# A change to a kernel

A Trainium2 kernel in raw Bass. Each change is traced through the code before it is run; then its result is given, and at the end why.

## The inputs

From the reference program:

~~~python
kernel_name = 'mk_gnn_ffn_d2_gnn_r32_93c08c'
~~~

The reference program's inputs, by name, type and shape:

~~~text
x: float32 [3125, 256]
src: int32 [50000]
dst: int32 [50000]
edge_attr_3: float32 [50000, 3]
L0_gnn_Wp1: float32 [256, 256]
L0_gnn_bp1: float32 [256]
L0_gnn_Wm1: float32 [256, 512]
L0_gnn_bm1: float32 [256]
L0_gnn_Wm2: float32 [256, 512]
L0_gnn_bm2: float32 [256]
L0_gnn_Wm3: float32 [256, 512]
L0_gnn_bm3: float32 [256]
L0_gnn_ln2_g: float32 [256]
L0_gnn_ln2_b: float32 [256]
L0_gnn_ln3_g: float32 [256]
L0_gnn_ln3_b: float32 [256]
L0_ffn_Wg: float32 [256, 8]
L0_ffn_bg: float32 [8]
L0_ffn_W1: float32 [8, 256, 1024]
L0_ffn_b1: float32 [8, 1024]
L0_ffn_W2: float32 [8, 1024, 256]
L0_ffn_b2: float32 [8, 256]
L1_gnn_W: float32 [256, 256]
L1_gnn_a_src: float32 [8, 32]
L1_gnn_a_dst: float32 [8, 32]
L1_gnn_edge_W: float32 [256, 3]
L1_gnn_edge_b: float32 [256]
L1_gnn_bias: float32 [256]
L1_ffn_gate_w: float32 [256, 16]
L1_ffn_gate_b: float32 [16]
L1_ffn_w1: float32 [16, 256, 512]
L1_ffn_w2: float32 [16, 256, 512]
L1_ffn_w3: float32 [16, 512, 256]
~~~

## The kernel

This version passes the check below. Parts that the changes do not touch are left out, as marked.

~~~python
from contextlib import ExitStack, contextmanager
import concourse.bass as bass
from concourse import mybir
ALU = mybir.AluOpType
ACT = mybir.ActivationFunctionType
AX = mybir.AxisListType
F32 = mybir.dt.float32
BF16 = mybir.dt.bfloat16
I32 = mybir.dt.int32
U32 = mybir.dt.uint32
P = 128
N = 3125
NB = 25
NPAD = P * NB
E = 50000
EC = 392
EPAD = P * EC
D = 256
# ... lines 19 to 30 left out
        self.sem, self.base, self.made = sem, 16, 0
    def at(self, n):
        return self.base + n
class Chain:
    def __init__(self, eng, sem, at=0):
        self.eng, self.sem, self.n = eng, sem, at
    def mark(self, ins):
        self.n = self.n + 1
        ins.then_inc(self.sem, 1)
    def sync(self):
        self.eng.wait_ge(self.sem, self.n)
    def link(self, ins):
        self.mark(ins)
        self.sync()
# ... lines 45 to 51 left out
        self.nc, self.ctx = nc, ctx
# ... lines 53 to 57 left out
    def sem(self, name):
        handle = self.stage_ctx.enter_context(self.nc.semaphore(name))
        self.stage_sems.append(handle)
        return handle
# ... lines 62 to 68 left out
    def sb(self, name, shape, dt=F32, ctx=None):
        return (ctx or self.ctx).enter_context(self.nc.sbuf_tensor("sb_" + name, shape, dt))
# ... lines 71 to 80 left out
    g.cur = g.sb("cur", [P, NB, D])
    g.new = g.sb("new", [P, NB, D])
    g.stats = g.sb("stats", [P, NB, 6])
    g.moments = g.sb("moments", [P, NB, 2])
    g.src_at = g.sb("src_at", [P, EC + 14], I32)
# ... lines 86 to 88 left out
    g.before = g.sb("before", [P, 1])
# ... lines 90 to 92 left out
    g.keep_neg = g.sb("keep_neg", [P, EC])
    g.cont_neg = g.sb("cont_neg", [P, P])
@staged
def constants(g):
    nc = g.nc
    g.ident = g.sb("ident", [P, P])
# ... lines 99 to 101 left out
    g.ones = g.sb("ones", [P, P])
    g.onesb = g.sb("onesb", [P, P], BF16)
    g.node_base = g.sb("node_base", [P, P])
    g.ramp = g.sb("ramp", [P, P])
# ... lines 106 to 108 left out
    g.first_node = g.sb("first_node", [P, 1])
    g.head_of = g.sb("head_of", [H, D + H])
    g.tiles = Tiles(g)
    zero_done, tri_done, ramp_done = g.sem("zero_done"), g.sem("tri_done"), g.sem("ramp_done")
    with nc.Block() as block:
        @block.gpsimd
        def _(pool):
            pool.memset(g.ident[:], 0.0).then_inc(zero_done, 1)
# ... lines 117 to 157 left out
class LayerWeights:
    FIRST = "L0_gnn_Wp1"
# ... lines 160 to 165 left out
        g.w, g.row, g.wide = {}, {}, {}
# ... lines 167 to 173 left out
        for n, (matrix, bias) in self.gates.items():
# ... lines 175 to 188 left out
        for at in range(0, self.PLANES, 32):
# ... lines 190 to 221 left out
        for n, (matrix, bias) in self.gates.items():
# ... lines 223 to 260 left out
class EdgeCount:
    U = 7
# ... lines 263 to 265 left out
        sb = lambda n, s, d=F32: g.sb(tag + "_" + n, s, d, ctx)
# ... lines 267 to 275 left out
        self.ch = ch = Chain(dve, self.chain)
# ... lines 277 to 282 left out
    def hot(self, dve, n):
        U, h = self.U, n % 2
# ... lines 285 to 287 left out
        dve.tensor_tensor(self.hot_a[:, h, :, :], self.part_b[:, cols].unsqueeze(2).broadcast_to([P, U, P]),
                          self.g.rampb[:].unsqueeze(1).broadcast_to([P, U, P]), ALU.is_equal).then_inc(self.hot_done, 1)
        dve.tensor_tensor(self.hot_b[:, h, :, :], self.col_b[:, cols].unsqueeze(2).broadcast_to([P, U, NB]),
                          self.g.rampb[:, 0:NB].unsqueeze(1).broadcast_to([P, U, NB]),
                          ALU.is_equal).then_inc(self.hot_done, 1)
# ... lines 293 to 301 left out
    def range(self, dve, ps):
        ch, g = self.ch, self.g
        dve.wait_ge(self.counted, 1)
        ch.link(dve.tensor_copy(self.count[:], ps[:, 0:NB]))
        ch.link(dve.tensor_tensor_scan(self.upto[:], g.ones[:, 0:NB], self.count[:], 0.0, ALU.mult, ALU.add))
        dve.tensor_copy(self.row_sum[:], self.upto[:, NB - 1:NB]).then_inc(self.ranged, 1)
    def offsets(self, dve, ps):
        ch, g = self.ch, self.g
# ... lines 310 to 312 left out
class NodeCount:
    U = 7
# ... lines 315 to 317 left out
        sb = lambda n, s, d=F32: g.sb("node_count_" + n, s, d, ctx)
        self.part, self.col, self.col_b = sb("part", [P, EC]), sb("col", [P, EC]), sb("col_b", [P, EC], BF16)
        self.step, self.hot = sb("step", [P, 2, self.U, P], BF16), sb("hot", [P, 2, self.U, NB], BF16)
        self.sums, self.count, self.upto = sb("sums", [P, NB]), sb("count", [P, NB]), g.upto
        self.row_sum, self.tmp = sb("row_sum", [P, 1]), sb("tmp", [P, NB])
        sem = lambda n: g.sem("node_count_" + n)
# ... lines 324 to 327 left out
        self.ch = ch = Chain(dve, self.chain)
        dst = self.g.edge_rows[:, :, DST]
        floor_div(ch, dve, self.part[:], dst, NB, self.col[:])
        ch.link(dve.scalar_tensor_tensor(out=self.col[:], in0=self.part[:], scalar=-float(NB), in1=dst,
                                         op0=ALU.mult, op1=ALU.add))
        ch.mark(dve.tensor_copy(self.col_b[:], self.col[:]))
        dve.tensor_scalar(self.part[:], self.part[:], -1.0, 0.5, ALU.mult, ALU.add).then_inc(self.split_done, 1)
    def steps(self, act, n):
        U = self.U
# ... lines 337 to 340 left out
        for u in range(U):
            last = act.activation(self.step[:, n % 2, u, :], self.g.ramp[:], ACT.Sign,
                                  bias=self.part[:, U * n + u:U * n + u + 1], scale=1.0)
        last.then_inc(self.stepped, 1)
    def hots(self, dve, n):
        U = self.U
# ... lines 347 to 350 left out
        dve.tensor_tensor(self.hot[:, n % 2, :, :], self.col_b[:, U * n:U * (n + 1)].unsqueeze(2).broadcast_to([P, U, NB]),
                          self.g.rampb[:, 0:NB].unsqueeze(1).broadcast_to([P, U, NB]),
                          ALU.is_equal).then_inc(self.hot_done, 1)
    def add_up(self, pe, ps):
        U, g = self.U, self.g
# ... lines 356 to 369 left out
    def range(self, dve, ps):
        ch, g = self.ch, self.g
        dve.wait_ge(self.counted, 1)
        ch.link(dve.tensor_copy(self.count[:], ps[:, NB:2 * NB]))
        ch.mark(dve.tensor_scalar(g.has_edge[:], self.count[:], 0.0, None, ALU.is_gt))
        ch.link(dve.tensor_tensor_scan(self.upto[:], g.ones[:, 0:NB], self.count[:], 0.0, ALU.mult, ALU.add))
        dve.tensor_copy(self.row_sum[:], self.upto[:, NB - 1:NB]).then_inc(self.ranged, 1)
    def offsets(self, dve, ps):
        ch, g = self.ch, self.g
# ... lines 379 to 382 left out
class Tiles:
# ... lines 384 to 393 left out
        self.index, self.block, self.window = g.sb("tile_index", [P, 4]), g.sb("tile_blocks", [P, 4]), g.sb("tile_window", [P, 4], I32)
# ... lines 395 to 397 left out
        self.windows = g.dram("edge_windows", [EC, WINDOW])
# ... lines 399 to 417 left out
    def windows_act(self, act):
# ... lines 419 to 424 left out
        act.dma_start(self.ends[0:self.QUART, :], self.upto[P - 1:P - 1 + P * (NB - 1):P].rearrange("(a n) -> a n", a=1)
                      .broadcast_to([self.QUART, NB - 1]), allow_slow_non_contiguous=True).then_inc(self.ends_loaded, 16)
# ... lines 427 to 434 left out
        act.dma_start(self.windows[0:1, 5 * P:5 * P + 1], self.minus[:]).then_inc(self.windows_stored, 16)
# ... lines 436 to 447 left out
        ch = Chain(dve, self.encode_split)
# ... lines 449 to 455 left out
        self.ch = part
    def windows_dve(self, dve):
        g, ch, q = self.g, self.ch, slice(0, self.QUART)
        dve.wait_ge(self.ends_loaded, 16)
        floor_div(ch, dve, self.ends[q, :], self.ends[q, :], P, self.ends_tmp[q, :])
        ch.link(dve.scalar_tensor_tensor(out=self.ends[q, :], in0=self.ends[q, :], scalar=1.0, in1=g.ramp[q, 0:NB - 1],
                                         op0=ALU.add, op1=ALU.add))
        ch.link(dve.tensor_tensor(self.past[q], self.index[q, :].unsqueeze(2).broadcast_to([self.QUART, 4, NB - 1]),
                                  self.ends[q, :].unsqueeze(1).broadcast_to([self.QUART, 4, NB - 1]), ALU.is_ge))
        ch.link(dve.tensor_reduce(self.block[q, :], self.past[q], AX.X, ALU.add))
        dve.tensor_copy(self.block_i[q, :], self.block[q, :]).then_inc(self.indexed, 1)
        dve.tensor_tensor(self.window[q, :], self.index[q, :], self.block[q, :], ALU.subtract).then_inc(self.window_chosen, 1)
        ch.link(dve.tensor_scalar(self.node[:], g.ramp[:, 0:NB], g.first_node[:, 0:1], None, ALU.add))
        ch.link(dve.tensor_scalar(self.pos[:], g.upto[:], -1.0, None, ALU.add))
        floor_div(ch, dve, self.pos[:], self.pos[:], P, self.pos_tmp[:])
        ch.link(dve.scalar_tensor_tensor(out=self.pos[:], in0=self.pos[:], scalar=float(P), in1=self.node[:],
                                         op0=ALU.mult, op1=ALU.add))
        dve.tensor_scalar(g.sum_row[:], self.pos[:], 0.0, None, ALU.max)
    def windows_pool(self, pool):
# ... lines 475 to 478 left out
        for k in range(4):
            pool.indirect_dma_start(out=g.edge_window[q, k, :], out_offset=None, in_=self.windows,
                                    in_offset=bass.IndirectOffsetOnAxis(ap=self.window[q, k:k + 1], axis=0))\
                .then_inc(self.q.sem, 16)
    def begin_tables(self, ctx):
        g = self.g
        sb = lambda n, s, d=F32: g.sb("tiles_" + n, s, d, ctx)
        self.first_node, self.within, self.local = sb("first_node", [P, 4]), sb("within", [P, 4, P]), sb("local", [P, 4, P])
# ... lines 487 to 493 stand in the diff
        self.turned, self.taken, self.stored = g.sem("tiles_turned"), g.sem("tiles_taken"), g.sem("tables_stored")
    def tables_dve(self, dve):
        g, q, n = self.g, slice(0, self.QUART), self.QUART
        ch = self.ch = Chain(dve, self.chain)
        W = g.edge_window
        dst, before = W[q, :, 0:P], W[q, :, 5 * P]
        dve.wait_ge(self.q.sem, self.q.at(64))
        ch.link(dve.tensor_scalar(self.first_node[q], self.block[q], float(P), None, ALU.mult))
        ch.link(dve.tensor_tensor(self.local[q], dst, self.first_node[q].unsqueeze(2).broadcast_to([n, 4, P]), ALU.subtract))
        ch.link(dve.tensor_scalar(self.within[q], self.local[q], 0.0, None, ALU.is_ge))
        ch.link(dve.scalar_tensor_tensor(out=self.within[q], in0=self.local[q], scalar=float(P), in1=self.within[q],
                                         op0=ALU.is_lt, op1=ALU.mult))
        ch.link(dve.scalar_tensor_tensor(out=self.local[q], in0=self.local[q], scalar=1.0, in1=self.within[q],
# ... lines 507 to 512 left out
        ch.link(dve.tensor_tensor(self.comes[q], W[q, :, 0], before, ALU.is_equal))
        ch.mark(dve.tensor_tensor(self.comes[q], self.comes[q], self.within[q, :, 0], ALU.mult))
        ch.link(dve.tensor_tensor(self.one[q], self.local[q, :, 0], self.local[q, :, P - 1], ALU.is_equal))
# ... lines 516 to 522 left out
        dve.tensor_tensor(self.goes_wide[q], g.ones[q].unsqueeze(1).broadcast_to([n, 4, P]),
                          self.goes[q].unsqueeze(2).broadcast_to([n, 4, P]), ALU.mult).then_inc(self.goes_ready, 1)
    def attr_dve(self, dve, step):
        g, q, ch = self.g, slice(0, self.QUART), self.ch
# ... lines 527 to 543 left out
    def tables_pe(self, pe):
        g, n = self.g, self.QUART
        out = lambda k: self.ps[:, n * k:n * (k + 1)]
        pe.wait_ge(self.local_ready, 1)
        for k in range(4):
            end = pe.transpose(out(k), g.edge_window[0:n, k, P:2 * P], g.ident[0:n, 0:n])
        end.then_inc(self.turned, 1)
        pe.wait_ge(self.taken, 1)
        for k in range(4):
            end = pe.transpose(out(k), self.local[0:n, k, :], g.ident[0:n, 0:n])
        end.then_inc(self.turned, 1)
        pe.wait_ge(self.goes_ready, 1)
        pe.wait_ge(self.taken, 2)
        for k in range(4):
            end = pe.matmul(out(k), self.goes_wide[0:n, k, :], g.ident[0:n, 0:n], start=True, stop=True)
        end.then_inc(self.turned, 1)
# ... lines 560 to 570 left out
def prologue(g, src, dst, attr, x, w, weights_ctx, table):
    nc = g.nc
    weights = g.weights = LayerWeights(g, w)
# ... lines 574 to 579 left out
    R = 5
# ... lines 581 to 586 left out
    with ExitStack() as ctx:
        sb = lambda n, s, d=F32: g.sb(n, s, d, ctx)
        rows = g.edge_rows
        weights.allocate_bias(ctx)
        with ExitStack() as load_ctx:
# ... lines 592 to 598 left out
            with nc.Block() as block:
# ... lines 600 to 633 left out
                def _(pool):
                    pool.memset(weights.by_head[:], 0.0)
                    pool.memset(weights.bias_planes[:], 0.0)
                    pool.memset(weights.first_bias[:], 0.0).then_inc(bias_filled, 1)
# ... lines 638 to 648 left out
                def _(pe):
                    pe.wait_ge(steps_ready, 1)
                    pe.matmul(ps_steps[:, 0:1], g.ones[:], steps_down[:], start=True, stop=True).then_inc(steps_added, 1)
# ... lines 652 to 678 left out
def place_edges(g, ctx):
# ... lines 680 to 683 left out
    U = 8
    ROUNDS = EC // U
    sb = lambda n, s, d=F32: g.sb(n, s, d, ctx)
# ... lines 687 to 704 left out
    hot_ready = g.sem("hot_slots_ready")
# ... lines 706 to 709 left out
    with nc.Block() as block:
        @block.tensor
        def _(pe):
            unsorted = pe.value_load(g.unsorted[0:1, 0:1], min_val=0, max_val=1)
            with pe.If(unsorted > 0):
                counting.add_up(pe, ps_count)
                pe.wait_ge(start_ready, 1)
                pe.matmul(ps_seen[:, 0:NB], g.ident[:], start[:], start=True, stop=True).then_inc(seen_ready, 1)
                def step(c, k, last=False):
                    hot, hot_col = hot_a[:, k, :], hot_b[:, k, :]
                    pe.wait_ge(turned_copied, c + 1)
                    pe.transpose(ps_hotT[:, k % 2, 0:P], hot, g.identb[:]).then_inc(turned, 1)
# ... lines 722 to 733 left out
                with pe.Fori(0, ROUNDS) as i:
                    pe.wait_ge(hot_ready, 2 * i + 2)
# ... lines 736 to 756 left out
        def _(dve):
            unsorted = dve.value_load(g.unsorted[0:1, 0:1], min_val=0, max_val=1)
            with dve.If(unsorted > 0):
# ... lines 760 to 768 left out
                with dve.Fori(0, ROUNDS) as i:
                    dve.wait_ge(seen_ready, U * i + 1)
                    dve.tensor_tensor(hot_a[:], part_base[:, ds(U * i, U)].unsqueeze(2).broadcast_to([P, U, P]),
                                      g.node_base[:].unsqueeze(1).broadcast_to([P, U, P]), ALU.is_equal).then_inc(hot_ready, 1)
                    dve.tensor_tensor(hot_b[:], col[:, ds(U * i, U)].unsqueeze(2).broadcast_to([P, U, NB]),
                                      g.ramp[:, 0:NB].unsqueeze(1).broadcast_to([P, U, NB]), ALU.is_equal)\
                       .then_inc(hot_ready, 1)
                    dve.wait_ge(hot_ready, 2 * i + 2)
# ... lines 777 to 815 left out
def first_layer(g, x_loaded, first_loaded, table):
    nc = g.nc
    R, BANKS = 5, 3
    weights, name = g.weights, g.weights.FIRST
# ... lines 820 to 828 left out
    with ExitStack() as ctx:
        sb = lambda n, s, d=F32: g.sb("first_" + n, s, d, ctx)
# ... lines 831 to 837 left out
        ps_y = g.ps("first_y", [P, BANKS, 512], ctx=ctx)
        with nc.Block() as block:
            @block.vector
            def _(dve):
                def statistics(i):
# ... lines 843 to 845 left out
                    for b in range(R * i, R * (i + 1)):
                        dve.wait_ge(stats_done, b + 1)
                        dve.bn_aggr(g.moments[:, b, :], g.stats[:, b, :]).then_inc(own, 1)
                    cols = slice(R * i, R * (i + 1))
                    dve.wait_ge(own, R * (i + 1))
                    dve.tensor_scalar(var[:, cols], g.moments[:, cols, 1], EPS, None, ALU.add).then_inc(var_ready, 1)
# ... lines 852 to 886 left out
            def _(act):
                act.wait_ge(weights_turned, 1)
                act.copy(g.w[name][:], ps_w[:, :, 0:D]).then_inc(weights_copied, 1)
                def take(b):
                    act.wait_ge(multiplied, b + 1)
                    act.activation(g.new[:, b, :], ps_y[:, b % BANKS, 0:D], ACT.Relu).then_inc(taken, 1)
# ... lines 893 to 909 left out
            def _(pe):
                pe.wait_ge(first_loaded, 64)
                weights.turn_first(pe, ps_w, weights_turned)
                def turn(b):
                    pe.wait_ge(normed, b + 1)
                    if b >= BANKS:
                        pe.wait_ge(copied, b - BANKS + 1)
                    for j in range(2):
                        end = pe.transpose(ps_t[:, b % BANKS, j * P:(j + 1) * P], g.cur[:, b, j * P:(j + 1) * P], g.ident[:])
                    end.then_inc(turned, 1)
# ... lines 920 to 935 left out
                pe.matmul(ps_w[:, 0, 0:P], goes_on_row[:], g.ident[:], start=True, stop=True).then_inc(cont_turned, 1)
            @block.sync
            def _(sp):
                table_v = table.rearrange("(p b) f -> p b f", p=P)
                for b in range(0, NB, R):
                    sp.wait_ge(taken, b + R)
                    sp.dma_start(table_v[:, b:b + R, :], g.new[:, b:b + R, :]).then_inc(stored, 16)
                sp.wait_ge(stored, 16 * (NB // R))
@staged
def normalise(g, name, src, out, scale=None, shift=None, add_to=None, table=None, have_moments=False):
# ... lines 946 to 952 left out
    with ExitStack() as ctx:
        stats, moments = g.stats, g.moments
        neg_mean, var = g.sb(name + "_neg_mean", [P, NB], ctx=ctx), g.sb(name + "_variance", [P, NB], ctx=ctx)
        std, rstd = g.sb(name + "_stdev", [P, NB], ctx=ctx), g.sb(name + "_rstdev", [P, NB], ctx=ctx)
        with nc.Block() as block:
            @block.vector
            def _(dve):
                if not have_moments:
                    for b in range(NB + 2):
                        if b < NB:
                            dve.bn_stats(stats[:, b, :], src[:, b, :]).then_inc(stats_done, 1)
                        if b >= 2:
                            dve.wait_ge(stats_done, b - 1)
                            dve.bn_aggr(moments[:, b - 2, :], stats[:, b - 2, :]).then_inc(own, 1)
                    dve.wait_ge(own, NB)
                dve.tensor_scalar(var[:], moments[:, :, 1], EPS, None, ALU.add).then_inc(var_ready, 1)
                dve.tensor_scalar(neg_mean[:], moments[:, :, 0], -1.0, None, ALU.mult).then_inc(mean_ready, 1)
# ... lines 970 to 988 left out
            def _(act):
# ... lines 990 to 992 left out
                for b in (by_act if scale is None else range(NB)):
                    act.activation(out[:, b, :], src[:, b, :], ACT.Identity, bias=neg_mean[:, b:b + 1], scale=1.0)\
                       .then_inc(centred, 1)
                if scale is None:
                    act.wait_ge(rstd_ready, 1)
                    for j, b in enumerate(by_act):
# ... lines 999 to 1006 left out
            if table is not None:
                @block.sync
                def _(sp):
                    table_v = table.rearrange("(p b) f -> p b f", p=P)
                    R = 5
                    for b in range(0, NB, R):
                        sp.wait_ge(shifted, b + R)
# ... lines 1014 to 1023 stand in the diff
    sizes = [COLS] * (EC // COLS - 1) + [3, 2, 2]
    starts = [sum(sizes[:j]) for j in range(len(sizes))]
    last = len(sizes) - 1
    reached, turned, carried = g.sem(name + "_reached"), g.sem(name + "_turned"), g.sem(name + "_carried")
    x_turned, x_copied, x_multiplied, x_taken = (g.sem(name + "_x_turned"), g.sem(name + "_x_copied"),
                                                 g.sem(name + "_x_multiplied"), g.sem(name + "_x_taken"))
    pool_in, best_turned, best_copied, multiplied, added, finished, stats_done = (
        g.sem(name + "_pool_in"), g.sem(name + "_best_turned"), g.sem(name + "_best_copied"), g.sem(name + "_multiplied"),
        g.sem(name + "_added"), g.sem(name + "_finished"), g.sem(name + "_stats_done"))
    table_stored = g.sem(name + "_table_stored")
    got = g.dma_counts[0:RING + 3]
    last_got = g.dma_counts[0:SLOTS]
    stored = [g.sem(f"{name}_stored{k}") for k in range(RING)]
    ends_got, ends_stored = g.dma_counts[RING + 3], g.dma_counts[RING + 4]
# ... lines 1038 to 1055 stand in the diff
            g.weights.begin_later(ps_x[:, BANKS - 1, :], ps_c)
            COUNT_FROM, HALVES_A_GROUP = 22, 2
        if windows:
            g.tiles.begin_windows(ctx)
        if tables:
            g.tiles.begin_tables(ctx)
        with nc.Block() as block:
            @block.scalar
            def _(act):
                if first:
                    g.weights.load_later(act)
                    g.weights.copy_later(act)
                for b in range(NB):
# ... lines 1069 to 1071 left out
                    act.copy(x_t[:, b % 2, :], ps_x[:, b % 2, 0:D]).then_inc(x_copied, 1)
                    act.wait_ge(x_multiplied, b + 1)
                    act.copy(product[:, b, :], ps_y[:, b % 2, 0:D]).then_inc(x_taken, 1)
                if first:
                    for half in range(counting.HALVES):
                        counting.steps(act, half)
                    act.wait_ge(g.weights.small, g.weights.n_small)
                if windows:
                    g.tiles.windows_act(act)
                if tables:
                    g.tiles.tables_act(act)
                for b in range(NB):
                    act.wait_ge(best_turned, b + 1)
                    if b >= BANKS:
                        act.wait_ge(multiplied, b - BANKS + 1)
                    act.copy(x_t[:, b % BANKS, :], ps_x[:, b % BANKS, 0:D]).then_inc(best_copied, 1)
            @block.gpsimd
            def _(pool):
                for j, (at, n) in enumerate(zip(starts, sizes)):
                    for c in range(at, at + n):
# ... lines 1092 to 1097 stand in the diff
                            .then_inc(landed(j)[0].sem, 16)
                for k in range(RING):
                    pool.wait_ge(stored[k], 16 * len([j for j in range(len(sizes)) if j % RING == k]))
                ends = bass.IndirectOffsetOnAxis(ap=g.first_end[:], axis=0)
                pool.indirect_dma_start(out=end_row[:], out_offset=None, in_=states, in_offset=ends).then_inc(ends_got.sem, 16)
                pool.wait_ge(carried, 2)
                pool.indirect_dma_start(out=states, out_offset=ends, in_=end_row[:], in_offset=None).then_inc(ends_stored.sem, 16)
                pool.wait_ge(ends_stored.sem, ends_stored.at(16))
                for b in range(NB):
                    k = b % SLOTS
                    if b >= SLOTS:
                        pool.wait_ge(pool_in, b - SLOTS + 1)
                    pool.indirect_dma_start(
                        out=last_row[:, k, :], out_offset=None, in_=states,
                        in_offset=bass.IndirectOffsetOnAxis(ap=g.last_at[:, b:b + 1], axis=0)).then_inc(last_got[k].sem, 16)
                if windows:
# ... lines 1114 to 1122 stand in the diff
                    for c in range(at, at + n):
                        if c == 0:
# ... lines 1125 to 1132 stand in the diff
                        for half in range(max(at, 0), min(at + HALVES_A_GROUP, counting.HALVES)):
                            counting.hots(dve, half)
                        if at == counting.HALVES + HALVES_A_GROUP:
                            counting.take(dve, ps_count)
                        if at == counting.HALVES + 2 * HALVES_A_GROUP:
# ... lines 1138 to 1152 stand in the diff
                    end = dve.tensor_tensor_scan(runs[:, j, 1:P + 1], g.cont_neg[:], ps_t[:, j * P:(j + 1) * P],
                                                 -BIG, ALU.add, ALU.max)
                end.then_inc(carried, 1)
                dve.wait_ge(turned, 2)
                dve.wait_ge(ends_got.sem, ends_got.at(16))
                dve.scalar_tensor_tensor(out=end_row[:], in0=ps_c[:, 0:D], scalar=g.carry_in_neg[:, 0:1], in1=end_row[:],
                                         op0=ALU.add, op1=ALU.max).then_inc(carried, 1)
                dve.wait_ge(x_taken, NB)
                for t in range(NB + 8):
                    b = t
                    if b < NB:
                        q = last_got[b % SLOTS]
                        dve.wait_ge(q.sem, q.at(q.made + 16 * (b // SLOTS + 1)))
# ... lines 1166 to 1170 left out
                    if 0 <= b < NB:
                        dve.wait_ge(multiplied, b + 1)
                        dve.tensor_tensor(product[:, b, :], product[:, b, :], ps_y[:, b % BANKS, 0:D], ALU.add)\
                           .then_inc(added, 1)
                    b = t - 5
                    if 0 <= b < NB:
                        dve.wait_ge(added, b + 1)
                        if residual is None:
                            dve.tensor_scalar(out[:, b, :], product[:, b, :], 0.0, None, ALU.max).then_inc(finished, 1)
                        else:
                            dve.scalar_tensor_tensor(out=out[:, b, :], in0=product[:, b, :], scalar=0.0,
                                                     in1=residual[:, b, :], op0=ALU.max, op1=ALU.add).then_inc(finished, 1)
                    b = t - 6
                    if moments and 0 <= b < NB:
# ... lines 1185 to 1187 left out
                    if moments and 0 <= b < NB:
                        dve.wait_ge(stats_done, b + 1)
                        dve.bn_aggr(g.moments[:, b, :], g.stats[:, b, :])
            @block.tensor
            def _(pe):
                def turn(b):
                    if b >= 2:
                        pe.wait_ge(x_copied, b - 1)
                    for j in range(2):
                        end = pe.transpose(ps_x[:, b % 2, j * P:(j + 1) * P], x[:, b, j * P:(j + 1) * P], g.ident[:])
                    end.then_inc(x_turned, 1)
                if first:
# ... lines 1200 to 1207 stand in the diff
                    if b >= 2:
                        pe.wait_ge(x_taken, b - 1)
                    for j in range(2):
# ... lines 1211 to 1219 stand in the diff
                    end = pe.transpose(ps_t[:, j * P:(j + 1) * P], state[:, (EC - 1) % U, j * P:(j + 1) * P], g.ident[:])
                end.then_inc(turned, 1)
                pe.wait_ge(carried, 1)
                for j in range(2):
                    end = pe.transpose(ps_c[:, j * P:(j + 1) * P], runs[:, j, 0:P], g.ident[:])
                end.then_inc(turned, 1)
                def turn_best(b):
# ... lines 1227 to 1229 left out
                    for j in range(2):
                        end = pe.transpose(ps_x[:, b % BANKS, j * P:(j + 1) * P], best[:, b % R, j * P:(j + 1) * P], g.ident[:])
# ... lines 1232 to 1246 left out
            def _(sp):
                for j, (at, n) in enumerate(zip(starts, sizes)):
                    sp.wait_ge(reached, min(at + n + 1, EC))
                    sp.dma_start(states_v[:, at:at + n, :],
                                 state[:, at % U:at % U + n, :]).then_inc(stored[j % RING], 16)
                for k in range(RING):
                    sp.wait_ge(stored[k], 16 * len([j for j in range(len(sizes)) if j % RING == k]))
# ... lines 1254 to 1260 left out
        q.made = q.made + 16 * len(range(k, NB, SLOTS))
    for q in g.dma_counts:
        q.base, q.made = q.base + q.made, 0
# ... lines 1264 to 1268 left out
def dense(g, name, x, weights, width, out, table=None, relu_bias=None):
    nc = g.nc
    R, BANKS = 5, 3
# ... lines 1272 to 1274 left out
    with ExitStack() as ctx:
        x_t = g.sb(name + "_x_t", [P, BANKS, D], ctx=ctx)
        ps_t = g.ps(name + "_t", [P, BANKS, 512], ctx=ctx)
        ps_y = g.ps(name + "_y", [P, BANKS, 512], ctx=ctx)
        with nc.Block() as block:
            @block.tensor
            def _(pe):
                def turn(b):
                    if b >= BANKS:
                        pe.wait_ge(copied, b - BANKS + 1)
                    for j in range(2):
                        last = pe.transpose(ps_t[:, b % BANKS, j * P:(j + 1) * P], x[:, b, j * P:(j + 1) * P], g.ident[:])
                    last.then_inc(turned, 1)
                turn(0)
                turn(1)
                for b in range(NB):
# ... lines 1291 to 1296 left out
                    for j in range(2):
                        last = pe.matmul(y, x_t[:, b % BANKS, j * P:(j + 1) * P], weights[:, j, :],
                                         start=(j == 0), stop=(j == 1))
                    last.then_inc(multiplied, 1)
# ... lines 1301 to 1329 left out
def attention(g, name, table, states, x, bias):
    nc = g.nc
    B, PAIRS, QUADS = 8, 4, 2
    BATCHES = TILES // B
    W, A, L = D + 2 * H, D + H, HD + 1
    QUART, SLOTS = TILES // 4, 3 * B
    PARTS = 5
    R = 5
    sem = lambda n: g.sem(name + "_" + n)
# ... lines 1339 to 1349 left out
    ends_turned, joined, share_chain, argued_chain = sem("ends_turned"), sem("joined"), sem("share_chain"), sem("argued_chain")
    got = g.dma_counts[0:6]
    ends_got, firsts_got, firsts_stored = g.dma_counts[6], g.dma_counts[7], g.dma_counts[8]
# ... lines 1353 to 1357 left out
    ends_got.made, firsts_got.made, firsts_stored.made = 64, 64, 64
    states_v = states.rearrange("(t j) f -> j t f", j=P)
    slots = lambda first, n: slice(first % SLOTS, first % SLOTS + n)
    with ExitStack() as ctx:
        sb = lambda n, s, d=F32: g.sb(name + "_" + n, s, d, ctx)
        rows = sb("rows", [P, NB, A])
        at_src = sb("at_src", [P, SLOTS, W])
        spread = sb("spread", [P, 2, B * P])
# ... lines 1366 to 1370 left out
        cur, new, spare = flat(g.cur), flat(g.new), g.edge_flat[:]
        state = cur[:, 0:2 * B * W].rearrange("p (s t f) -> p s t f", s=2, t=B)
        hot = cur[:, 2 * B * W:2 * B * W + 4 * 4 * P].rearrange("p (s t j) -> p s t j", s=4, t=4)
# ... lines 1374 to 1388 left out
        share = new[:, 4 * A:4 * A + R * D].rearrange("p (r f) -> p r f", r=R)
# ... lines 1390 to 1398 left out
        with nc.Block() as block:
            @block.sync
            def _(sp):
# ... lines 1402 to 1420 left out
                def store(i):
                    sp.wait_ge(evicted, B * (i + 1))
                    sp.dma_start(states_v[:, B * i:B * (i + 1), :], state[:, i % 2, :, :]).then_inc(states_stored[i % 2], 16)
# ... lines 1424 to 1431 left out
            def _(pool):
# ... lines 1433 to 1442 left out
                for index, to, q in ((g.row_last, 0, ends_got), (g.row_first, 4, firsts_got)):
                    for k in range(4):
                        pool.indirect_dma_start(
                            out=at_src[0:QUART, to + k, :], out_offset=None, in_=states,
                            in_offset=bass.IndirectOffsetOnAxis(ap=index[0:QUART, k:k + 1], axis=0)).then_inc(q.sem, 16)
# ... lines 1448 to 1462 left out
            def _(pe):
# ... lines 1464 to 1517 left out
                pe.wait_ge(ends_got.sem, ends_got.at(64))
# ... lines 1519 to 1543 left out
            def _(act):
# ... lines 1545 to 1565 left out
                def evict(k, half):
                    for t in range(4 * k + 2 * half, 4 * k + 2 * half + 2):
# ... lines 1568 to 1571 left out
                        act.copy(state[:, i % 2, t % B, :], ps_sum[:, t % 2, 0:W]).then_inc(evicted, 1)
# ... lines 1573 to 1595 left out
            def _(dve):
# ... lines 1597 to 1599 left out
                dve.tensor_tensor(x[:], x[:], bias.unsqueeze(1).broadcast_to([P, NB, D]), ALU.add).then_inc(ready, 1)
# ... lines 1601 to 1607 left out
                def product(p):
# ... lines 1609 to 1648 left out
                def weigh(k):
                    dve.wait_ge(parts_in, k + 1)
                    p = part[:, k % PARTS, :, :]
                    dve.tensor_tensor(p[:, :, 0:D].rearrange("p t (h l) -> p t h l", h=H),
                                      by_head(at_src[:, slots(4 * k, 4), 0:A])[:, :, :, 0:HD],
                                      p[:, :, D:A].unsqueeze(3).broadcast_to([P, 4, H, HD]), ALU.mult).then_inc(weighed, 1)
                def build_hot(k):
                    if k >= 4:
                        dve.wait_ge(summed, 4 * (k - 3))
                    dve.tensor_tensor(hot[:, k % 4, :, :], g.tile_node[:, 4 * k:4 * k + 4].unsqueeze(2).broadcast_to([P, 4, P]),
                                      g.ramp[:].unsqueeze(1).broadcast_to([P, 4, P]), ALU.is_equal).then_inc(hot_built, 1)
                build_spread(0)
                for s in range(BATCHES + 2):
                    new, last, old = s < BATCHES, 1 <= s <= BATCHES, s >= 2
# ... lines 1663 to 1719 left out
                first = at_src[0:n, 4:8, :]
# ... lines 1721 to 1738 left out
                row = at_src[:, 8:8 + 2 * R, :].rearrange("p (i r) f -> p i r f", i=2)
# ... lines 1740 to 1753 left out
        q.made = q.made + 16 * len(range(k, NB, 2 * R))
    for q in g.dma_counts:
        q.base, q.made = q.base + q.made, 0
class Mixture:
    STREAMS = 4
    def __init__(self, g, name, experts, hidden, gated):
        self.name, self.experts, self.hidden, self.gated = name, experts, hidden, gated
        self.pairs = 2 * NB
        tiles = (2 * N + experts * (P - 1)) // P
        self.tiles = tiles + -tiles % self.STREAMS
# ... lines 1764 to 1768 left out
def gate(g, m, x):
    nc, n, X = g.nc, m.name, m.experts
    R, BANKS = 5, 3
    CHUNKS = NB // R
    weights, biases = g.w[n], g.wide[n]
    sem = lambda k: g.sem(n + "_gate_" + k)
# ... lines 1775 to 1779 left out
    with ExitStack() as ctx:
        sb = lambda k, s, d=F32: g.sb(n + "_gate_" + k, s, d, ctx)
# ... lines 1782 to 1784 left out
        ps_y = g.ps(n + "_gate_y", [P, BANKS, 512], ctx=ctx)
        with nc.Block() as block:
# ... lines 1787 to 1846 left out
            def _(pe):
                def turn(b):
                    pe.wait_ge(normed, b + 1)
                    if b >= BANKS:
                        pe.wait_ge(copied, b - BANKS + 1)
                    for j in range(2):
                        end = pe.transpose(ps_t[:, b % BANKS, j * P:(j + 1) * P], g.cur[:, b, j * P:(j + 1) * P], g.ident[:])
                    end.then_inc(turned, 1)
# ... lines 1855 to 1867 left out
            def _(sp):
                table_v = m.x_table.rearrange("(p b) f -> p b f", p=P)
                for b in range(0, NB, R):
                    sp.wait_ge(normed, b + R)
                    sp.dma_start(table_v[:, b:b + R, :], g.cur[:, b:b + R, :]).then_inc(stored, 16)
                sp.wait_ge(stored, 16 * (NB // R))
@staged
def route(g, m, biases):
# ... lines 1876 to 1882 left out
    S = m.STREAMS
    if biases:
        HC = m.hidden // P
# ... lines 1886 to 1891 left out
    with ExitStack() as ctx:
        sb = lambda k, s, d=F32: g.sb(n + "_" + k, s, d, ctx)
        best, which = m.best, m.which
        chosen, hot, upto = sb("chosen", [P, NB, 2]), sb("hot", [P, C, X]), sb("upto", [P, C, X])
# ... lines 1896 to 1911 left out
        with nc.Block() as block:
# ... lines 1913 to 1998 left out
            if biases:
                @block.sync
                def _(sp):
                    sp.dma_start(raw_b1[:], biases[0]).then_inc(biases_loaded, 16)
                    sp.dma_start(m.b2[:], biases[1].unsqueeze(0).broadcast_to([P, X, D])).then_inc(biases_loaded, 16)
                    sp.wait_ge(biases_loaded, 32)
            @block.tensor
            def _(pe):
                if biases:
                    pe.wait_ge(biases_loaded, 32)
                    for j in range(HC):
                        last = pe.transpose(ps_b1[:, j * X:(j + 1) * X], raw_b1[:, j * P:(j + 1) * P], g.ident[0:X, 0:X])
                    last.then_inc(biases_turned, 1)
                pe.wait_ge(summed, 1)
                pe.matmul(ps[:, 0, 0:X], g.below[:], expert_sum[:], start=True, stop=True)
                pe.matmul(ps[:, 1, 0:X], g.ones[:], expert_sum[:], start=True, stop=True).then_inc(totals, 1)
                pe.wait_ge(placed_ready, 1)
                for j in range(C):
                    last = pe.matmul(ps_node[:, 0:3 * m.tiles], hot_in[:, j, :],
                                     node_parts[:, j, :, :].rearrange("p k t -> p (k t)"), start=(j == 0), stop=(j == C - 1))
                last.then_inc(node_ready, 1)
@staged
def experts(g, m, weights_in, weights_out, x, final):
    nc = g.nc
    n, HC = m.name, m.hidden // P
    NI = len(weights_in)
    COLS = HC * NI * P
    T, S = m.tiles, m.STREAMS
# ... lines 2027 to 2034 left out
    R = 5
    rows_stored, first, second = g.sem(n + "_rows_stored"), g.sem(n + "_first_added"), g.sem(n + "_second_added")
# ... lines 2037 to 2043 left out
    with ExitStack() as ctx:
        sb = lambda k, s, d=F32: g.sb(n + "_" + k, s, d, ctx)
# ... lines 2046 to 2048 left out
        row, row_t, out = pair(g.new, 0, 2), pair(g.new, 2, 2), pair(g.new, 4, 2)
# ... lines 2050 to 2054 left out
        with nc.Block() as block:
# ... lines 2056 to 2098 left out
            def _(pe):
# ... lines 2100 to 2103 left out
                def turn(i, k):
                    i, k = i + k // S, k % S
                    t, s = S * i + k, k % 2
                    pe.wait_ge(row_loaded[s].sem, row_loaded[s].at(8 * S * i + 16 * (k // 2) + 16))
                    pe.wait_ge(copied, t + 1)
                    for j in range(2):
                        last = pe.transpose(ps_t[:, s, j * P:(j + 1) * P], row[:, s, j * P:(j + 1) * P], g.ident[:])
                    last.then_inc(turned, 1)
                def hidden(i, k):
# ... lines 2113 to 2116 left out
                    for j in range(NI):
                        pe.wait_ge(w_in_loaded[k][j], 16 * (i + 1))
                        if j == 1:
                            last.then_inc(half_hidden, 1)
                        for c in range(HC):
                            for half in range(2):
                                last = pe.matmul(ps_h[:, s, (j * HC + c) * P:(j * HC + c + 1) * P],
                                                 w_in[:, k, j, half, c * P:(c + 1) * P],
                                                 row_t[:, s, half * P:(half + 1) * P], start=(half == 0), stop=(half == 1))
                    last.then_inc(hidden_ready, 1)
                def output(i, k):
# ... lines 2128 to 2132 left out
                    for c in range(HC):
                        last = pe.matmul(ps_o[:, s, 0:D], act_t[:, s, c * P:(c + 1) * P], w_out[:, k, c, :],
                                         start=(c == 0), stop=(c == HC - 1))
                    last.then_inc(out_ready, 1)
# ... lines 2137 to 2151 left out
            def _(act):
# ... lines 2153 to 2161 left out
                def activate(t, s):
# ... lines 2163 to 2169 left out
                    else:
                        for c in range(HC):
                            last = act.activation(act_t[:, s, c * P:(c + 1) * P], ps_h[:, s, c * P:(c + 1) * P],
                                                  ACT.Gelu, bias=b1[:, ds(expert * HC + c, 1)])
                        last.then_inc(active, 1)
# ... lines 2175 to 2190 left out
            def _(dve):
# ... lines 2192 to 2223 left out
                for t in range(NB + 4):
                    for b, j, added in ((t, 0, first), (t - 1, 1, second)):
# ... lines 2226 to 2229 left out
                        else:
                            dve.wait_ge(first, b + 1)
# ... lines 2232 to 2262 left out
        m.ctx = ctx
# ... lines 2264 to 2267 left out
def write_program(nc, A, out):
    with ExitStack() as ctx:
        g = Program(nc, ctx)
        constants(g)
        mix0, mix1 = Mixture(g, "L0_ffn", 8, 1024, False), Mixture(g, "L1_ffn", 16, 512, True)
        resident(g)
        table, states = g.dram("table", [NPAD, D]), g.dram("states", [EPAD, D])
        with ExitStack() as weights_ctx:
            prologue(g, A["src"], A["dst"], A["edge_attr_3"], A["x"], A, weights_ctx, table)
# ... lines 2277 to 2285 stand in the diff
        W = D + 2 * H
        head_table, head_states = g.dram("head_table", [NPAD, W]), g.dram("head_states", [TILES * P, W])
        normalise(g, "norm4", g.x, g.cur, have_moments=True)
        with ExitStack() as scope:
            heads = g.sb("heads", [P, NB, W], ctx=scope)
            dense(g, "heads", g.cur, g.w["L1_gnn_W"], W, heads, head_table)
# ... lines 2292 to 2308 left out
~~~

## The check

Each version is built for the chip and then run in the instruction-level simulator with its race detector on. The run must end, and the outputs must be finite and agree with the reference within bounds. A version can fail by a data race, a semaphore race, a deadlock, NaN or inf, wrong values, a read of memory that it has not written, or a refusal by the build. The simulator fills memory that was never written with NaN and refuses most reads of bytes that still belong to an earlier tile.

## Change 1, to the kernel above

~~~diff
--- before.py
+++ after.py
@@ -487,7 +487,7 @@
         self.local_b, self.flags = sb("local_b", [P, 4, P], BF16), sb("flags", [P, 4, 2, P])
         self.attr_part = sb("attr_part", [P, 9, 4, P], BF16)
         self.comes, self.one, self.goes = sb("comes", [P, 4]), sb("one", [P, 4]), sb("goes", [P, 4])
-        self.goes_wide, self.row, self.end = sb("goes_wide", [P, 4, P]), sb("row", [P, 4]), sb("end", [P, 2, 4])
+        self.goes_wide, self.row, self.end = self.within, sb("row", [P, 4]), sb("end", [P, 2, 4])
         self.ps = g.ps("tiles", [P, 512], ctx=ctx)
         self.chain, self.local_ready, self.flags_ready = g.sem("tables_chain"), g.sem("local_ready"), g.sem("flags_ready")
         self.attr_ready, self.goes_ready = g.sem("attr_ready"), g.sem("goes_ready")
@@ -1014,10 +1014,10 @@
                         sp.dma_start(table_v[:, b:b + R, :], out[:, b:b + R, :]).then_inc(stored, 16)
                     sp.wait_ge(stored, 16 * (NB // R))
 @staged
-def pool_layer(g, name, table, states, x, weights, bias, product, residual, out, next_table=None, moments=False, first=False, windows=False, tables=False):
+def pool_layer(g, name, table, states, x, weights, bias, product, residual, out, next_table=None, moments=False, first=False, windows=False, tables=False, share=0):
     nc = g.nc
     COLS = 7
-    RING = 7
+    RING = 6 if share and tables else 7
     U = COLS * RING
     R, BANKS = 5, 3
     SLOTS = 2 * R
@@ -1038,18 +1038,28 @@
     states_v = states.rearrange("(p c) f -> p c f", p=P)
     def landed(j):
         q = got[RING + j - last + 2] if j > last - 3 else got[j % RING]
-        return q, 16 * sizes[j] if j > last - 3 else 16 * COLS * (j // RING + 1)
-    for j, n in enumerate(sizes):
-        landed(j)[0].made = landed(j)[0].made + 16 * n
+        return q, 16 * (gathered[j] if j > last - 3 else sum(gathered[j % RING:j + 1:RING]))
+    by_pe = [starts[j] + COLS - 1 for j in range(share - 1, last - 2, share)] if share else []
+    gathered = [n - (at + COLS - 1 in by_pe) for at, n in zip(starts, sizes)]
+    for j in range(len(sizes)):
+        landed(j)[0].made = landed(j)[0].made + 16 * gathered[j]
     with ExitStack() as ctx:
         state = g.sb(name + "_state", [P, U, D], ctx=ctx)
         runs = g.sb(name + "_runs", [P, 2, P + 1], ctx=ctx)
         end_row = g.sb(name + "_end_row", [P, D], ctx=ctx)
         x_t = g.sb(name + "_x_t", [P, BANKS, D], ctx=ctx)
         last_row, best = state[:, 0:SLOTS, :], state[:, SLOTS:SLOTS + R, :]
+        if share:
+            wide_ready, spread, hot_ready, row_ready = (g.sem(name + "_wide_ready"), g.sem(name + "_spread"),
+                                                        g.sem(name + "_hot_ready"), g.sem(name + "_row_ready"))
+            share_chain = g.sem(name + "_share_chain")
+            ids, src_f = g.sb(name + "_ids", [P, NB], ctx=ctx), g.sb(name + "_src_f", [P, len(by_pe)], ctx=ctx)
+            src_wide = g.sb(name + "_src_wide", [P, P], ctx=ctx)
+            hot = g.sb(name + "_hot", [P, NB, P], ctx=ctx)
         ps_x = g.ps(name + "_x", [P, BANKS, 512], ctx=ctx)
         ps_y = g.ps(name + "_y", [P, BANKS, 512], ctx=ctx)
         ps_t, ps_c = ps_y[:, BANKS - 1, :], g.ps(name + "_c", [P, 512], ctx=ctx)
+        shared_row = lambda i: (ps_x if i % 2 else ps_y)[:, BANKS - 1, 0:D]
         if first:
             ps_count = g.ps("node_counts", [P, 512], F32, ctx)
             counting = NodeCount(g, ctx)
@@ -1092,6 +1102,8 @@
                         if c >= U and c % COLS == 0:
                             before = c // COLS - RING
                             pool.wait_ge(stored[before % RING], 16 * (before // RING + 1))
+                        if c in by_pe:
+                            continue
                         pool.indirect_dma_start(
                             out=state[:, c % U, :], out_offset=None, in_=table,
                             in_offset=bass.IndirectOffsetOnAxis(ap=g.src_at[:, c:c + 1], axis=0))\
@@ -1114,9 +1126,27 @@
                     g.tiles.windows_pool(pool)
             @block.vector
             def _(dve):
+                def widen(i):
+                    if i >= 1:
+                        dve.wait_ge(spread, i)
+                    dve.tensor_scalar(src_wide[:], g.ones[:], src_f[:, i:i + 1], None, ALU.mult).then_inc(wide_ready, 1)
+                def build_hot(i):
+                    dve.wait_ge(spread, i + 1)
+                    if i >= 1:
+                        dve.wait_ge(row_ready, i)
+                    dve.scalar_tensor_tensor(out=hot[:], in0=ps_c[:, 0:P].unsqueeze(1).broadcast_to([P, NB, P]),
+                                             scalar=0.0, in1=ids[:].unsqueeze(2).broadcast_to([P, NB, P]),
+                                             op0=ALU.add, op1=ALU.is_equal).then_inc(hot_ready, 1)
                 dve.memset(runs[:, :, 0:1], -BIG)
                 if first:
                     counting.split(dve)
+                if share:
+                    ch = Chain(dve, share_chain)
+                    ch.mark(dve.tensor_scalar(ids[:], g.ramp[:, 0:NB], g.first_node[:, 0:1], None, ALU.add))
+                    ch.link(dve.tensor_copy(src_f[:], g.src_at[:, by_pe[0]:by_pe[-1] + 1:COLS * share]))
+                    widen(0)
+                    build_hot(0)
+                    widen(1)
                 for j, (at, n) in enumerate(zip(starts, sizes)):
                     q, upto = landed(j)
                     dve.wait_ge(q.sem, q.at(upto))
@@ -1125,8 +1155,12 @@
                             dve.sem_inc(reached, 1)
                             continue
                         dve.wait_ge(reached, c)
+                        row = state[:, c % U, :]
+                        if c in by_pe:
+                            dve.wait_ge(row_ready, by_pe.index(c) + 1)
+                            row = shared_row(by_pe.index(c))
                         dve.scalar_tensor_tensor(out=state[:, c % U, :], in0=state[:, (c - 1) % U, :],
-                                                 scalar=g.keep_neg[:, c:c + 1], in1=state[:, c % U, :],
+                                                 scalar=g.keep_neg[:, c:c + 1], in1=row,
                                                  op0=ALU.add, op1=ALU.max).then_inc(reached, 1)
                     if first:
                         at = HALVES_A_GROUP * (j - COUNT_FROM)
@@ -1138,15 +1172,19 @@
                             counting.range(dve, ps_count)
                         if at == counting.HALVES + 3 * HALVES_A_GROUP:
                             counting.offsets(dve, ps_count)
+                    if share and j % share == 0 and j // share + 1 < len(by_pe):
+                        build_hot(j // share + 1)
+                        if j // share + 2 < len(by_pe):
+                            widen(j // share + 2)
                     if windows and j == 3:
                         g.tiles.split_encode(dve)
-                    if windows and j == 10:
+                    if windows and j == 12 * share:
                         g.tiles.windows_dve(dve)
                     if tables and j == 2:
                         g.tiles.tables_dve(dve)
                     if tables and j in (4, 5, 6):
                         g.tiles.attr_dve(dve, j - 4)
-                    if tables and j == 9:
+                    if tables and j == 9 * share + 1:
                         g.tiles.take_dve(dve)
                 dve.wait_ge(turned, 1)
                 for j in range(2):
@@ -1200,8 +1238,7 @@
                     g.weights.turn_later(pe)
                     pe.wait_ge(g.weights.copied, len(g.weights.blocks) + 1)
                     pe.wait_ge(g.weights.small, g.weights.n_small)
-                turn(0)
-                for b in range(NB):
+                def mix(b):
                     if b + 1 < NB:
                         turn(b + 1)
                     pe.wait_ge(x_copied, b + 1)
@@ -1211,9 +1248,36 @@
                         pe.matmul(ps_y[:, b % 2, 0:D], x_t[:, b % 2, j * P:(j + 1) * P], weights[:, j, :],
                                   start=(j == 0), stop=False)
                     pe.matmul(ps_y[:, b % 2, 0:D], g.ones[0:1, :], bias, start=False, stop=True).then_inc(x_multiplied, 1)
+                def spread_sources(i):
+                    pe.wait_ge(wide_ready, i + 1)
+                    if i >= 1:
+                        pe.wait_ge(hot_ready, i)
+                    pe.matmul(ps_c[:, 0:P], src_wide[:], g.ident[:], start=True, stop=True).then_inc(spread, 1)
+                def pick_rows(i):
+                    pe.wait_ge(hot_ready, i + 1)
+                    if i >= 2:
+                        pe.wait_ge(reached, by_pe[i - 2] + 1)
+                    for b in range(NB):
+                        end = pe.matmul(shared_row(i), hot[:, b, :], x[:, b, :], start=(b == 0), stop=(b == NB - 1))
+                    end.then_inc(row_ready, 1)
+                turn(0)
+                if share:
+                    spread_sources(0)
+                    n = len(by_pe)
+                    for i in range(n):
+                        if i + 1 < n:
+                            spread_sources(i + 1)
+                        pick_rows(i)
+                        for b in range(min(NB, 3 * i), min(NB, 3 * i + 3)):
+                            mix(b)
+                        if tables and i == 9:
+                            g.tiles.tables_pe(pe)
+                else:
+                    for b in range(NB):
+                        mix(b)
                 if first:
                     counting.add_up(pe, ps_count)
-                if tables:
+                if tables and not share:
                     g.tiles.tables_pe(pe)
                 pe.wait_ge(reached, EC)
                 for j in range(2):
@@ -2277,9 +2341,9 @@
             w, row = g.w, g.row
             pool_layer(g, "layer1", table, states, g.cur, w["L0_gnn_Wm1"], row["L0_gnn_bm1"][:], g.new, None, g.cur,
                        next_table=table, first=True)
-        pool_layer(g, "layer2", table, states, g.cur, w["L0_gnn_Wm2"], row["L0_gnn_bm2"][:], g.new, g.cur, g.new, moments=True, windows=True)
+        pool_layer(g, "layer2", table, states, g.cur, w["L0_gnn_Wm2"], row["L0_gnn_bm2"][:], g.new, g.cur, g.new, moments=True, windows=True, share=3)
         normalise(g, "norm2", g.new, g.cur, g.wide["L0_gnn_ln2_g"][:], g.wide["L0_gnn_ln2_b"][:], None, table, True)
-        pool_layer(g, "layer3", table, states, g.cur, w["L0_gnn_Wm3"], row["L0_gnn_bm3"][:], g.new, g.cur, g.new, moments=True, tables=True)
+        pool_layer(g, "layer3", table, states, g.cur, w["L0_gnn_Wm3"], row["L0_gnn_bm3"][:], g.new, g.cur, g.new, moments=True, tables=True, share=3)
         normalise(g, "norm3", g.new, g.cur, g.wide["L0_gnn_ln3_g"][:], g.wide["L0_gnn_ln3_b"][:], g.x, None, True)
         mixture(g, mix0, g.x, (A["L0_ffn_b1"], A["L0_ffn_b2"]),
                 [A["L0_ffn_W1"]], A["L0_ffn_W2"])
~~~

### Trace

1. Hunks in order.
   - `begin_tables`: `self.goes_wide` becomes `self.within`, both [P, 4, P] fp32.
   - `pool_layer` signature gains `share`; `RING = 6 if share and tables else 7`, so layer 3 gets U = 42 and layers 1 and 2 keep 49.
   - `landed`, `by_pe`, `gathered`: DMA counts per group.
   - New buffers `ids`, `src_f`, `src_wide`, `hot`; semaphores `wide_ready`, `spread`, `hot_ready`, `row_ready`, `share_chain`; `shared_row` uses bank 2 of `ps_y` or `ps_x`.
   - gpsimd skips the gather of columns in `by_pe`.
   - DVE: `widen`, `build_hot`, row source taken from PSUM, moved `windows_dve` (j == 36) and `take_dve` (j == 28).
   - PE: `mix`, `spread_sources`, `pick_rows`, `tables_pe` at i == 9.
   - Calls: layers 2 and 3 get `share=3`.

2. Counts. `sizes` is 55 sevens plus 3, 2, 2, so 58 groups and `last` = 57. `range(2, 55, 3)` gives j = 2, 5, ..., 53: 18 groups, columns 20, 41, ..., 377. The slice `by_pe[0]:by_pe[-1] + 1:COLS * share` is 20:378:21, 18 columns, matching `src_f`. `gathered` is 6 for those groups and 7 otherwise; the tails start at 385, 388, 390, and adding 6 gives no member of `by_pe`. Group 8 with RING 6 waits for `gathered[2:9:6]` = 6 + 6 = 12 transfers. The gpsimd loop skips exactly those. `gathered` is bound before the first call of `landed`. Counts agree.

3. Ring of 42. Is a state slot overwritten before its store? At c = 42, `before` = 0 and gpsimd waits `stored[0]` ≥ 16. A skipped column is the seventh of its group, so the wait on the first column stays. DVE writes slot 20 only after the group's other gathers have landed, and those followed that wait. The tail at 385 lies at slots 7 to 13, formerly group 49's; c = 385 waits for that store. Safe.

4. The one-hot product. `matmul(ps_c[:, 0:P], src_wide[:], g.ident[:])` gives out[m, n] = src[n], since a matmul computes lhsT.T @ rhs. `hot[p, b, j]` compares src[j] with `ids[p, b]`, the node number built as in `windows_dve`. Summing over b picks the row of `x`, and the table view `"(p b) f"` has the same numbering. Operands are legal: PE writes PSUM, and each DVE instruction takes at most one PSUM tensor beside SBUF tensors.

5. First trips of the handshake. `ch.link` waits for both chain increments, so `ids` and `src_f` are complete before `widen(0)`. PE: spread(0), then spread(1) waits `wide_ready` ≥ 2 and `hot_ready` ≥ 1. DVE: `widen(0)`, `build_hot(0)` after `spread` ≥ 1, `widen(1)`. This moves. At j = 0, `build_hot(1)` waits `spread` ≥ 2 and `row_ready` ≥ 1; pick_rows(0) gives the latter. At j = 2, column 20 waits `row_ready` ≥ 1. Middle, i = 9: hot 9 is built at j = 24 and consumed at j = 29. Last, i = 17: hot 17 is built at j = 48 and used at j = 53. No cycle.

6. PSUM. May PE rewrite a row bank under a DVE read? pick_rows(i) waits `reached` ≥ `by_pe[i - 2] + 1`, which is raised by the instruction that read row i − 2, so the bank is free. DVE reads the other tensor's bank 2 meanwhile. `mix` uses banks 0 and 1. `ps_c` is rewritten by spread(i) only after `hot_ready` ≥ i. `ps_t`, in `ps_y` bank 2, is touched only after `pe.wait_ge(reached, EC)`. Closed.

7. Moved table work. Mix 24 comes at i = 8, which needs hot 8 from j = 21. ACT reaches `windows_act` after it, well before `windows_dve` at j = 36. `tables_pe` follows pick_rows(9), whose hot comes at j = 24; `take_dve` is at j = 28, and before it j = 27 needs only `spread` 11 and `row_ready` 10, both ahead of `tables_pe`. Whether `attr_dve` at j = 4 to 6 waits on ACT stands in omitted lines.

8. Alias. `goes_wide` is written after the chain's printed reads of `within`, with linked instructions between. Whether omitted lines read `within` later is not shown. The SBUF total cannot be formed; layer 3 gives back 7 KiB from `state`.

9. The shared DMA counters under RING 6. `got = g.dma_counts[0:RING + 3]` is 0 to 8. `last_got = g.dma_counts[0:SLOTS]` is 0 to 9, as SLOTS = 10. `ends_got, ends_stored = g.dma_counts[RING + 3], g.dma_counts[RING + 4]` is 9 and 10. With RING 7 these were 10 and 11, outside `last_got`. Now `ends_got` and `last_got[9]` are one counter. Does some wait allow for that?

10. Layer 3 values, with base B for counter 9. Every line from `sizes` to the Block is printed, and none sets `ends_got.made`; tail groups use 6, 7 and 8. So `q.made` is 0 for counter 9 when the DVE code is laid out; additions to `made` after the Block come too late. gpsimd gathers `end_row` and raises counter 9 to B + 16. DVE waits `ends_got.at(16)`, met, and gives `carried` 2; gpsimd then issues the `last_row` gathers for b = 0 to 9. At b = 9 DVE runs `dve.wait_ge(q.sem, q.at(q.made + 16 * (b // SLOTS + 1)))`, that is B + 16, already true. It does not wait for gather 9, which ends at B + 32.

11. Does another wait cover gather 9? DVE waited for gather 8 on counter 8, but the Trainium skill's DMA page says that nothing orders DMAs across the engines and that only the full completion increment shows the data landed. gpsimd waits only on `pool_in`. The lines after the wait (omitted) must consume `last_row[:, 9, :]`, the only purpose of that wait, since `pool_in` frees the slot and `best` is built from it. So the DVE read of state slot 9 and the DMA write to it are unordered on every schedule.

12. Continuation. At b = 19 the wait is for B + 32, which gather 9's increment meets. That is the same fault again, but later. Even a stale value, from earlier state rows, would be finite, so the race is what shows first.

13. Weighing. The shared-row path, its counts and its banks hold. The certain fault is counter 9 in layer 3: the wait for gather 9 is satisfied by the `end_row` gather. At b = 9 that wait has only one, already ordered, increment meeting it, so the first complaint should be the unordered access to `last_row` slot 9; a semaphore complaint is the second possibility. Forecast: a data race in layer 3.

Verdict before the run: it fails with a data race (chance of passing: 4 in 100).

### Result

The version failed with a data race.

~~~text
RaceCondition: Single-core race (core 0)
READ(sb_layer3_state) without proper synchronization with prior op WRITE(sb_layer3_state) that updates gpsimd_dma9 to 176, but this READ only waited on gpsimd_dma9 >= 160. The prior op is SDMA packets on SWDGE queue 0 (qPoolDynamic) engines 0,1,2,3,4,5,6,7,8,9,10,11,12,13,14,15 (#1233 on engine 0).
Prior Instruction I-11828 :  PL DMACopy out=[dt.float32@sb_layer3_state_set+2304:[[10752, 128], [1, 256]]] in=[dt.float32@dram_states_set:[[256, 50176], [1, 256]], dt.int32@sb_last_at_set+9:[[25, 128], [1, 1]], R[Pool_last_index_11826]] queue=qPoolDynamic mode=Copy oob_is_err=True cce_op=AluOpType.bypass single_packet=False ant_dge_precooked=False  update:S[gpsimd_dma9]+=16
Current Instruction I-12948 : DVE TensorScalarPtr wait:S[layer3_best_turned]>=5 out=[dt.float32@sb_layer3_state_set+3584:[[10752, 128], [1, 256]]] in=[dt.float32@sb_layer3_state_set+2304:[[10752, 128], [1, 256]], dt.float32@sb_has_edge_set+9:[[25, 128], [1, 1]]] op0=AluOpType.mult reverse0=False op1=AluOpType.bypass reverse1=False apply_transpose=False is_tensor_scalar_addr=False is_scalar_tensor_tensor=False is_tensor_tensor_scan=False negate_second_output=False  update:S[layer3_pool_in]++1
~~~

## Trying a fix

Steps 9 to 11 found it: `gpsimd_dma9` is counter 9, so B is 144, `end_row` supplies the awaited 160, and gather 9 ends at 176. `RING = 6` set it off. The `ends` counters can lie past `last_got` again; indexing from `SLOTS` keeps layer 1's and layer 2's counters 10 and 11.

~~~diff
--- before.py
+++ after.py
@@ -1035,5 +1035,5 @@
     last_got = g.dma_counts[0:SLOTS]
     stored = [g.sem(f"{name}_stored{k}") for k in range(RING)]
-    ends_got, ends_stored = g.dma_counts[RING + 3], g.dma_counts[RING + 4]
+    ends_got, ends_stored = g.dma_counts[SLOTS], g.dma_counts[SLOTS + 1]
     states_v = states.rearrange("(p c) f -> p c f", p=P)
     def landed(j):
~~~

Counter 9 now carries only the `last_row` gathers in layer 3, so the wait for B + 16 means that gather 9 has landed, and B + 32 that gather 19 has. Counters 10 and 11 already exist for `RING` 7, and no space is added. Slot 13, the final state, lies inside `best`, but `turned` orders its reuse after PE's transposes of it, and gpsimd's waits on `stored`, ahead of the `last_row` gathers, order it after the stores. The remaining risk is a hidden reader of `within` after the alias, giving wrong values. Chance of passing: 88 in 100.

The patched version passed the check.

The patched version passes the check, which confirms that separate counters cure the fault; it was not run on a chip. It adds no wait, gives up no part of the change, and leaves layers 1 and 2 on their earlier counters. The pass shows no wrong value from the `within` alias, the risk that the forecast left open. The other printed users of counters show no second place to mend.

## Why change 1 failed

A wait on a transfer's own semaphore that is by itself to show that the transfer has landed must ask for a count that the other increments on that semaphore cannot reach without that transfer's own; here `end_row` reached the count without gather 9. With `RING` 7 the `ends` counters lay just past `last_got`, which protected these lines. A chip would be exposed too: the Trainium skill's DMA page says that only the full increment shows landed data and that nothing orders DMAs across engines; no chip run is shown.

The trace in hindsight. Steps 9 and 10 decided it, and both hold.

Step 2 is false in one phrase, "6 for those groups and 7 otherwise": the last three groups have 3, 2 and 2. Its 18 columns and the 12 transfers for group 8 recount correctly. Step 5's "consumed at j = 29" and "used at j = 53" hold for the rows picked with hot 9 and hot 17, not for `hot` itself: PE has read hot 9 before `build_hot(10)` overwrites it at j = 27, as that call waits for `row_ready` 10.

Step 11 rested on left-out lines for the reader of slot 9; the message shows it, a multiply that raises `layer3_pool_in`. Steps 7 and 8 left `attr_dve` and later reads of `within` open; the patched version keeps both changes and passes, which settles them for the check. The second fault of step 12, at b = 19, has the same cause and is absent from the patched version.

To carry over. When a ring size that also indexes a shared array of DMA counters changes, list the indices of every user again, and check that no counter gains a second user whose increments can meet a wait in place of those that it waits for. An increment that the wait does not count is safe when it is ordered after the wait or after the increments that the wait counted.
